# A change to a kernel

A Trainium2 kernel in Tile for eight cores. Each change is traced through the code before it is run; then its result is given, and at the end why.

## The inputs

From the reference program:

~~~python
kernel_name = 'mk_adj_resnorm_d2_adj_r2_7364a3'
~~~

The reference program's inputs, by name, type and shape, before any split over the cores:

~~~text
x: bfloat16 [16, 512, 512]
adj: bfloat16 [16, 512, 512]
L0_gnn_Wq: bfloat16 [512, 512]
L0_gnn_Wk: bfloat16 [512, 512]
L0_gnn_Wv: bfloat16 [512, 512]
L0_gnn_Wo: bfloat16 [512, 512]
L1_gnn_router_w: bfloat16 [512, 4]
L1_gnn_router_b: bfloat16 [4]
L1_gnn_expert_w: bfloat16 [4, 512, 512]
L1_gnn_bn_gamma: bfloat16 [4, 512]
L1_gnn_bn_beta: bfloat16 [4, 512]
~~~

## The kernel

This version passes the check below.

~~~python
import concourse.bass as bass
import concourse.replica_groups as rg
from concourse import mybir
from concourse.libnrt import PhysicalAddress
from concourse.masks import make_identity
AF = mybir.ActivationFunctionType
ALU = mybir.AluOpType
AX = mybir.AxisListType
F32 = mybir.dt.float32
BF = mybir.dt.bfloat16
U32 = mybir.dt.uint32
ENG = mybir.EngineType
NB = 2
D = 512
C = 4
H = 16
SCALE = 512 ** -0.5
EPS = 1e-5
ALL = ("core_a", "core_b", "hbm")
def input_shard_spec():
    return {"x": (ALL, None, None), "adj": (ALL, None, None)}
def _phys(logical):
    return PhysicalAddress.from_phys(rg.logical_to_physical_core_id(logical, 0))
def _mask(a, b):
    return rg.get_dma_mask_from_physical(a.phys, b.phys)
def kernel(tc, ins, outs):
    nc = tc.nc
    out = outs[0]
    x, adj = ins["x"], ins["adj"]
    PS = bass.MemoryType.PSUM
    from contextlib import ExitStack
    with ExitStack() as st:
        const = st.enter_context(tc.tile_pool(name="const", bufs=1))
        big = st.enter_context(tc.tile_pool(name="big", bufs=1))
        work = st.enter_context(tc.tile_pool(name="work", bufs=6))
        small = st.enter_context(tc.tile_pool(name="small", bufs=8))
        psum = st.enter_context(tc.tile_pool(name="psum", bufs=1, space=PS))
        n_ps = [0, 0, 0, 0]
        def at(bank_, shape, dt=F32):
            n_ps[0] += 1
            return psum.tile(shape, dt, name=f"ps{n_ps[0]}", offset=2048 * bank_)
        def slotS(shape):
            n_ps[1] += 1
            return at(2 * ((n_ps[1] - 1) % 3), shape)
        def mm(shape, dt=F32):
            n_ps[2] += 1
            return at(6 + (n_ps[2] - 1) % 2, shape, dt)
        def nat(ap):
            return ap.rearrange("(c p) d -> p c d", p=128)
        xn = [big.tile([128, C, D], BF, name=f"xn{b}") for b in range(NB)]
        WT = {k: const.tile([128, C, D], BF, name=f"WT_{k}") for k in "qkvo"}
        xT = [big.tile([128, C, D], BF, name=f"xT{b}", tag=f"xT{b}") for b in range(NB)]
        aT = [big.tile([128, C, D], BF, name=f"aT{b}") for b in range(NB)]
        Wd = {k: ins["L0_gnn_W" + k] for k in "qkvo"}
        W0 = {k: const.tile([128, D], BF, name=f"W0_{k}") for k in "qk"}
        for k in "qk":
            nc.sync.dma_start(out=W0[k][:], in_=Wd[k][0:128, :])
        nc.scalar.preload_act_table_set("natural_log_exp_and_others")
        nc.sync.dma_start_transpose(out=xT[0][:], in_=x[0])
        nc.sync.dma_start_transpose(out=aT[0][:], in_=adj[0])
        nc.sync.dma_start_transpose(out=WT["v"][:], in_=Wd["v"][:, :])
        for k in "qk":
            nc.sync.dma_start_transpose(out=WT[k][:, :, 128:], in_=Wd[k][128:, :])
        nc.sync.dma_start_transpose(out=xT[1][:], in_=x[1])
        nc.sync.dma_start_transpose(out=aT[1][:], in_=adj[1])
        nc.sync.dma_start_transpose(out=WT["o"][:], in_=Wd["o"][:, :])
        for b in range(NB):
            nc.sync.dma_start(out=xn[b][:], in_=nat(x[b]))
        ident = const.tile([128, 128], BF, name="ident")
        make_identity(nc, ident[:])
        ones = const.tile([128, D], BF, name="ones")
        nc.vector.memset(ones[:], 1.0)
        rw = const.tile([128, C, 4], BF, name="rw")
        rb = const.tile([128, 4], BF, name="rb")
        gb = const.tile([8, D], BF, name="gb")
        nc.sync.dma_start(out=rw[:], in_=ins["L1_gnn_router_w"].rearrange("(c p) e -> p c e", p=128))
        nc.sync.dma_start(
            out=rb[:], in_=ins["L1_gnn_router_b"].rearrange("(o e) -> o e", o=1).broadcast_to([128, 4]))
        nc.sync.dma_start(out=gb[0:4, :], in_=ins["L1_gnn_bn_gamma"][:, :])
        nc.sync.dma_start(out=gb[4:8, :], in_=ins["L1_gnn_bn_beta"][:, :])
        Wx = big.tile([128, 4, C, D], BF, name="Wx")
        nc.sync.dma_start(out=Wx[:], in_=ins["L1_gnn_expert_w"].rearrange("e (c p) k -> p e c k", p=128))
        iota = const.tile([128, 4], F32, name="iota")
        for e in range(4):
            nc.vector.memset(iota[:, e:e + 1], float(e))
        gbT = const.tile([128, C, 8], F32, name="gbT")
        E = [big.tile([128, C, D], BF, name=f"E{b}", tag=f"E{b}") for b in range(NB)]
        QT = [big.tile([128, C, D], BF, name=f"QT{b}", tag=f"QT{b}") for b in range(NB)]
        KT = [big.tile([128, C, D], BF, name=f"KT{b}", tag=f"KT{b}") for b in range(NB)]
        V = [big.tile([128, C, H, 33], BF, name=f"V{b}") for b in range(NB)]
        on = [big.tile([128, C, D], BF, name=f"on{b}", tag=f"on{b}") for b in range(NB)]
        rall = [const.tile([128, C, C, 4], F32, name=f"rall{b}") for b in range(NB)]
        for b in range(NB):
            nc.gpsimd.memset(V[b][:, :, :, 32:33], 1.0)
        oT = [big.tile([128, C, D], BF, name=f"oT{b}") for b in range(NB)]
        x1 = [big.tile([128, C, D], BF, name=f"x1_{b}", tag=f"QT{b}") for b in range(NB)]
        YT = [big.tile([128, C, D], BF, name=f"YT{b}", tag=f"xT{b}") for b in range(NB)]
        gT = [big.tile([128, C, D], BF, name=f"gT{b}", tag=f"on{b}") for b in range(NB)]
        NST, NCH = 8, 8
        idx2 = const.tile([128, NB], F32, name="idx2")
        every_i = const.tile([128, 8, NB], F32, name="every_i")
        every = const.tile([128, 8, NB * NST], F32, name="every")
        stat = const.tile([128, NB, NST], F32, name="stat")
        nc.vector.memset(stat[:], 0.0)
        acc = const.tile([128, C, 2], F32, name="acc")
        junk = const.tile([128, D], BF, name="junk")
        rwf = const.tile([128, C, 4], F32, name="rwf")
        sc8 = [const.tile([128, 8], F32, name=f"sc8{b}") for b in range(NB)]
        mi = [const.tile([128, 8], U32, name=f"mi{b}") for b in range(NB)]
        xr = [const.tile([128, C + 1, 4], F32, name=f"xr{b}") for b in range(NB)]
        ones_f = const.tile([128, 128], F32, name="ones_f")
        nc.gpsimd.memset(ones_f[:], 1.0)
        for b in range(NB):
            nc.vector.memset(sc8[b][:], -3.0e38)
        gsel = [const.tile([128, 2, C], F32, name=f"gsel{b}") for b in range(NB)]
        oneh = [const.tile([128, 4], F32, name=f"oneh{b}") for b in range(NB)]
        eps = const.tile([128, 1], F32, name="eps")
        nc.vector.memset(eps[:], EPS)
        warm = at(5, [128, D])
        for _ in range(5):
            nc.tensor.matmul(warm[:], ones[:, 0:128], ones[:], start=True, stop=True)
        mhalf = const.tile([128, 1], F32, name="mhalf")
        nc.vector.memset(mhalf[:], -0.5)
        mode = ["S"]
        post = ["v"]
        def bank(shape, dt=F32):
            if mode[0] == "S":
                n_ps[3] += 1
                return at((n_ps[3] - 1) % 5, shape, dt)
            return mm(shape, dt)
        def copy(eng, out, in_):
            if eng == "a":
                nc.scalar.copy(out=out, in_=in_)
            else:
                nc.vector.tensor_copy(out=out, in_=in_)
        pending = []
        def flush():
            while pending:
                pending.pop(0)[1]()
        def run(fn, *a):
            name = fn.__name__
            b = next((v for v in a if isinstance(v, int)), None)
            reads, writes = {
                "p_V": ([], ["V", b]), "emit_PV": ([["V", b]], ["on", b]),
                "t_o": ([["on", b]], ["oT", b]), "oproj": ([["oT", b]], None),
                "y_mm": ([], ["YT", b]), "yw": ([["YT", b]], None)}.get(name, ([], None)) if a else ([], None)
            if any(w in reads for w, _ in pending):
                flush()
            after = fn(*a)
            flush()
            if after is not None:
                pending.append((writes, after))
        def now(fn, *a):
            run(fn, *a)
            flush()
        def router_w():
            nc.gpsimd.tensor_scalar(out=rwf[:], in0=rw[:], scalar1=1.0 / 512, scalar2=None, op0=ALU.mult)
            for b in range(NB):
                nc.gpsimd.tensor_scalar(out=xr[b][:, C, :], in0=rb[:], scalar1=1.0 / 128, scalar2=None, op0=ALU.mult)
        def e_adj(b, kc):
            nc.scalar.activation(E[b][:, kc, :], aT[b][:, kc, :], AF.Exp, scale=2.0)
        def p_T(dst, w, b, g, eng="v"):
            ps = bank([128, D])
            for kc in range(C):
                nc.tensor.matmul(ps[:], WT[w][:, kc, g * 128:(g + 1) * 128], xT[b][:, kc, :],
                                 start=kc == 0, stop=kc == C - 1)
            return lambda: copy(eng, dst[:, g, :], ps[:])
        def p_V(b, mc):
            ps = bank([128, D])
            for kc in range(C):
                nc.tensor.matmul(ps[:], xT[b][:, kc, mc * 128:(mc + 1) * 128], WT["v"][:, kc, :],
                                 start=kc == 0, stop=kc == C - 1)
            return lambda: copy("v", V[b][:, mc, :, 0:32], ps[:].rearrange("p (h d) -> p h d", d=32))
        cnt = [0]
        S_of, P_of = {}, {}
        def emit_S(u):
            b, g, mc = u
            S_of[u] = [slotS([128, 2, D]) for _ in range(2)]
            for j in range(4):
                nc.tensor.matmul(S_of[u][j // 2][:, j % 2, :], KT[b][32 * j:32 * j + 32, g, mc * 128:(mc + 1) * 128],
                                 QT[b][32 * j:32 * j + 32, g, :], start=True, stop=True, tile_position=(32 * j, 0))
        def emit_exp(u):
            P_of[u] = work.tile([128, C, D], BF, name="P", bufs=7)
            for hf in range(2):
                nc.scalar.activation(P_of[u][:, 2 * hf:2 * hf + 2, :], S_of[u][hf][:], AF.Exp, scale=SCALE)
            del S_of[u]
        def emit_mult(u, hf):
            b, g, mc = u
            np_ = 1 + (mc + 1) % 2
            for eng, j0, j1 in ([(nc.vector, 2, 4)] if hf else [(nc.gpsimd, 0, np_), (nc.vector, np_, 2)]):
                if j0 == j1:
                    continue
                ebc = E[b][:, mc, :].rearrange("p (o n) -> p o n", o=1).broadcast_to([128, j1 - j0, D])
                eng.tensor_tensor(out=P_of[u][:, j0:j1, :], in0=P_of[u][:, j0:j1, :], in1=ebc, op=ALU.mult)
        def emit_PV(b, g, np_):
            os_ps = mm([128, 2, 4, 33])
            for i in range(2):
                for j in range(4):
                    n0 = (2 * np_ + i) * 128
                    for mc in range(C):
                        nc.tensor.matmul(os_ps[:, i, j, :], P_of[(b, g, mc)][:, j, n0:n0 + 128],
                                         V[b][:, mc, 4 * g + j, :], start=mc == 0, stop=mc == C - 1)
            def after():
                r = rall[b][:, g, 2 * np_:2 * np_ + 2, :]
                nc.vector.reciprocal(out=r, in_=os_ps[:, :, :, 32])
                nc.vector.tensor_tensor(
                    out=on[b][:, 2 * np_:2 * np_ + 2, g * 128:(g + 1) * 128].rearrange("p c (h d) -> p c h d", d=32),
                    in0=os_ps[:, :, :, 0:32],
                    in1=r.rearrange("p c (h o) -> p c h o", o=1).broadcast_to([128, 2, 4, 32]), op=ALU.mult)
            return after
        def t_o(b, g):
            tp = bank([128, D], BF)
            for c in range(C):
                nc.tensor.transpose(tp[:, c * 128:(c + 1) * 128], on[b][:, c, g * 128:(g + 1) * 128], ident[:])
            return lambda: copy("v", oT[b][:, g, :], tp[:])
        def ln_bn(src):
            s6 = small.tile([128, 6], F32, name="s6")
            nc.vector.bn_stats(out=s6[:], in_=src)
            mv = small.tile([128, 2], F32, name="mv")
            nc.vector.bn_aggr(out=mv[:], in_=s6[:])
            return mv
        def ln_rs(mv):
            r = small.tile([128, 1], F32, name="rs")
            nc.scalar.activation(r[:], mv[:, 1:2], AF.Ln, bias=eps[:])
            nc.scalar.activation(r[:], r[:], AF.Exp, scale=-0.5)
            return mv, r
        def ln_rs_p(mv):
            v = small.tile([128, 1], F32, name="ve")
            nc.gpsimd.tensor_scalar(out=v[:], in0=mv[:, 1:2], scalar1=EPS, scalar2=None, op0=ALU.add)
            r = small.tile([128, 1], F32, name="rp")
            nc.gpsimd.tensor_tensor(out=r[:], in0=v[:], in1=mhalf[:], op=ALU.pow)
            return mv, r
        def neg_mean_p(mvr):
            nm = small.tile([128, 1], F32, name="nmp")
            nc.gpsimd.tensor_scalar(out=nm[:], in0=mvr[0][:, 0:1], scalar1=mvr[1][:], scalar2=-1.0, op0=ALU.mult,
                                    op1=ALU.mult)
            return nm
        def ln_apply(dst, src, mvr):
            mv, r = mvr
            nc.vector.tensor_scalar(out=dst, in0=src, scalar1=mv[:, 0:1], scalar2=r[:], op0=ALU.subtract,
                                    op1=ALU.mult)
        z_of = {}
        def oproj(b, c):
            ps = bank([128, D])
            direct = post[0] == "a"
            if direct:
                nc.tensor.matmul(ps[:], ident[:], xn[b][:, c, :], start=True, stop=False)
            for g in range(C):
                nc.tensor.matmul(ps[:], oT[b][:, g, c * 128:(c + 1) * 128], WT["o"][:, g, :],
                                 start=g == 0 and not direct, stop=g == C - 1)
            def after():
                if direct:
                    z_of[b, c] = ps, ln_bn(ps[:])
                else:
                    z = work.tile([128, D], BF, name="z", bufs=4)
                    nc.vector.tensor_tensor(out=z[:], in0=ps[:], in1=xn[b][:, c, :], op=ALU.add)
                    z_of[b, c] = z, ln_bn(z[:])
            return after
        def x1_rs(b, c):
            z, mv = z_of[b, c]
            z_of[b, c] = z, ln_rs(mv)
        def ln_apply_act(dst, src, mvr):
            mv, r = mvr
            nm = small.tile([128, 1], F32, name="nm")
            nc.vector.scalar_tensor_tensor(out=nm[:], in0=mv[:, 0:1], scalar=-1.0, in1=r[:], op0=ALU.mult,
                                           op1=ALU.mult)
            nc.scalar.activation(dst, src, AF.Identity, scale=r[:], bias=nm[:])
        def x1_apply(b, c):
            z, mvr = z_of.pop((b, c))
            (ln_apply_act if post[0] == "a" else ln_apply)(x1[b][:, c, :], z[:], mvr)
        xm_of, rv_of = {}, {}
        def xm_mm(b, c):
            if c == 0:
                xm_of[b] = mm([128, C])
            for kc in range(C):
                nc.tensor.matmul(xm_of[b][:, kc:kc + 1], x1[b][:, c, kc * 128:(kc + 1) * 128], ones[:, 0:1],
                                 start=c == 0 and kc == 0, stop=c == C - 1, skip_group_check=True)
        def xr_mult(b):
            nc.vector.tensor_tensor(
                out=xr[b][:, 0:C, :], in0=rwf[:],
                in1=xm_of[b][:].rearrange("p (c o) -> p c o", o=1).broadcast_to([128, C, 4]), op=ALU.mult)
        def r1(b):
            for c in range(C):
                xm_mm(b, c)
            return lambda: xr_mult(b)
        def r2(b):
            sc_ps = mm([128, C + 1, 4])
            nc.tensor.matmul(sc_ps[:].rearrange("p c e -> p (c e)"), ones_f[:],
                             xr[b][:].rearrange("p c e -> p (c e)"), start=True, stop=True)
            def after():
                nc.vector.tensor_reduce(out=sc8[b][:, 0:4], in_=sc_ps[:].rearrange("p c e -> p e c"), axis=AX.X,
                                        op=ALU.add)
                mx = small.tile([128, 8], F32, name="mx")
                nc.vector.max(out=mx[:], in_=sc8[b][:])
                nc.vector.max_index(out=mi[b][:], in_max=mx[:], in_values=sc8[b][:])
            return after
        def r3(b):
            idx = idx2[:, b:b + 1]
            nc.vector.tensor_copy(out=idx, in_=mi[b][:, 0:1])
            nc.vector.tensor_scalar(out=oneh[b][:], in0=iota[:], scalar1=idx, scalar2=None, op0=ALU.is_equal)
            ohb = oneh[b][:].rearrange("p (o e) -> p o e", o=1).broadcast_to([128, 2 * C, 4])
            ga = small.tile([128, 2 * C, 4], F32, name="ga")
            nc.vector.tensor_tensor(out=ga[:], in0=gbT[:].rearrange("p c (t e) -> p (c t) e", t=2), in1=ohb,
                                    op=ALU.mult)
            nc.vector.tensor_reduce(out=gsel[b][:].rearrange("p t c -> p c t"),
                                    in_=ga[:].rearrange("p (c t) e -> p c t e", t=2), axis=AX.X, op=ALU.add)
        def y_mm(b, kc):
            ps = bank([128, D])
            for c in range(C):
                nc.tensor.matmul(ps[:], x1[b][:, c, kc * 128:(kc + 1) * 128], aT[b][:, c, :],
                                 start=c == 0, stop=c == C - 1)
            return lambda: copy(post[0], YT[b][:, kc, :], ps[:])
        def yw(b, k):
            if k == 0:
                rv_of[b] = nc.tensor.value_load(mi[b][0:1, 0:1], min_val=0, max_val=3)
            ps = at((6, 7, 4, 5)[k], [128, D]) if b else bank([128, D])
            parts = ((0, 256), (256, 512)) if b and k == C - 1 else ((0, 512),)
            for n0, n1 in parts:
                for dc in range(C):
                    w = Wx[:, bass.ds(rv_of[b], 1), dc, k * 128:(k + 1) * 128].rearrange("p o k -> p (o k)")
                    nc.tensor.matmul(ps[:, n0:n1], w, YT[b][:, dc, n0:n1], start=dc == 0, stop=dc == C - 1)
            def after():
                if b == 0:
                    nc.scalar.activation(gT[b][:, k, :], ps[:], AF.Identity, accum_out=acc[:, k, 0:1])
                    return
                s6 = small.tile([128, 2, 6], F32, name="s62")[:, 0:len(parts), :]
                for i, (n0, n1) in enumerate(parts):
                    nc.vector.bn_stats(out=s6[:, i, :], in_=ps[:, n0:n1])
                mean, var = stat[:, b, 2 * k:2 * k + 1], stat[:, b, 2 * k + 1:2 * k + 2]
                nc.vector.bn_aggr(out=stat[:, b, 2 * k:2 * k + 2], in_=s6)
                nc.vector.scalar_tensor_tensor(out=var, in0=mean, scalar=mean, in1=var, op0=ALU.mult, op1=ALU.add)
                nc.scalar.copy(out=gT[b][:, k, :], in_=ps[:])
            return after
        def t_gb():
            tpg = bank([128, C, 8], BF)
            for kc in range(C):
                nc.tensor.transpose(tpg[:, kc, :], gb[:, kc * 128:(kc + 1) * 128], ident[0:8, 0:8])
            nc.vector.tensor_copy(out=gbT[:], in_=tpg[:])
        jobs, chain = [], []
        done_at = {}
        def job(due, cost, fn, *a):
            jobs.append((due, cost, fn, a))
        def link(name, cost, deps, fn, *a):
            chain.append((name, cost, deps, fn, a))
        def next_link(slot):
            for n, (name, cost, deps, fn, a) in enumerate(chain):
                if all(d in done_at and slot >= done_at[d] + gap for d, gap in deps):
                    del chain[n]
                    run(fn, *a)
                    done_at[name] = slot
                    return cost
            return None
        def pour(slot, budget):
            while budget > 0:
                cost = next_link(slot)
                if cost is None:
                    if not jobs:
                        break
                    _, cost, fn, a = jobs.pop(0)
                    run(fn, *a)
                budget -= cost
            return budget
        def pour_due(due):
            while any(d <= due for d, *_ in jobs):
                _, _, fn, a = jobs.pop(0)
                run(fn, *a)
        TC, MC = 0.35, 1.06
        QKV = {"q": QT, "k": KT}
        job(4, MC, p_V, 0, 0)
        for g in range(1, C):
            for i, k in enumerate("qk"):
                job(4 * g - 3 + i, MC, p_T, QKV[k][0], k, 0, g)
                if g == 1:
                    job(4, MC, p_V, 0, 1 + i)
            if g == 1:
                job(4, MC, p_V, 0, 3)
        for k in "qk":
            job(13, MC, p_T, QKV[k][1], k, 1, 0)
        for i in range(C):
            job(14 + i, 0, e_adj, 1, i)
            job(19, MC, p_V, 1, i)
        for g in range(1, C):
            for k in "qk":
                job(13 + 4 * g, MC, p_T, QKV[k][1], k, 1, g)
        job(20, 0.1, t_gb)
        job(20, 0, router_w)
        for c in range(C):
            link(f"o{c}", MC, [("t3", 1)] + ([(f"o{c - 1}", 2)] if c else []), oproj, 0, c)
            link(f"rs{c}", 0, [(f"o{c}", 1)], x1_rs, 0, c)
            link(f"ap{c}", 0, [(f"rs{c}", 1)], x1_apply, 0, c)
        link("r1", 0.6, [(f"ap{c}", 1) for c in range(C)], r1, 0)
        link("r2", 0.1, [("r1", 1)], r2, 0)
        for kc in range(C):
            link(f"y{kc}", MC, [("r1", 0)] if kc < 2 else [("post", 0)], y_mm, 0, kc)
        link("r3", 0, [("r2", 1)], r3, 0)
        chain.sort(key=lambda l: l[1])
        units = [(b, g, mc) for b in range(NB) for g in range(C) for mc in range(C)]
        with tc.manual_schedule(engines={ENG.PE, ENG.Activation, ENG.DVE, ENG.Pool}):
            for k in "qk":
                tw = mm([128, C, 128], BF)
                for kc in range(C):
                    nc.tensor.transpose(tw[:, kc, :], W0[k][:, kc * 128:(kc + 1) * 128], ident[:])
                copy("v", WT[k][:, :, 0:128], tw[:])
            for _ in range(3):
                nc.tensor.matmul(warm[:], ones[:, 0:128], ones[:], start=True, stop=True)
            now(p_T, QT[0], "q", 0, 0, "a")
            now(p_T, KT[0], "k", 0, 0, "v")
            mode[0] = "M"
            emit_S(units[0])
            emit_exp(units[0])
            e_adj(0, 0)
            pv = []
            credit = 0.0
            held = []
            for i, u in enumerate(units):
                b, g, mc = u
                pour_due(i)
                if i + 1 < len(units):
                    if i % 4 == 3:
                        flush()
                    emit_S(units[i + 1])
                    emit_exp(units[i + 1])
                    if i + 1 < C:
                        e_adj(0, i + 1)
                flush()
                emit_mult(u, 0)
                credit = min(credit, 0) + 1.55
                jobs[0:0] = [h for _, h in held if _ <= i]
                held = [(d, h) for d, h in held if d > i]
                if pv:
                    credit = pour(i, credit - 1.2) + 1.2
                    emit_mult(u, 1)
                    pb, pg, ph = pv.pop(0)
                    run(emit_PV, pb, pg, ph)
                    credit -= 0.8
                    if ph == 1:
                        if pb == 0 and pg < C - 1:
                            flush()
                            for c in range(C):
                                nc.sync.dma_start_transpose(out=oT[0][:, pg:pg + 1, c * 128:(c + 1) * 128],
                                                            in_=on[0][:, c, pg * 128:(pg + 1) * 128])
                        else:
                            if pb == 0:
                                done_at["t3"] = i + 1
                            held.append((i + (1 if pb == 0 else 2), (99, TC, t_o, (pb, pg))))
                    credit = pour(i, credit)
                else:
                    credit = pour(i, credit - 0.8) + 0.8
                    emit_mult(u, 1)
                    credit = pour(i, credit)
                if mc == C - 1:
                    pv += [(b, g, 0), (b, g, 1)]
            flush()
            for _, (_, _, fn, a) in held:
                run(fn, *a)
            assert not jobs, jobs
            b = 1
            mode[0], post[0] = "P", "a"
            assert n_ps[1] % 3 == 1
            zp = [at(2 + c, [128, D])[:] for c in range(C)]
            def z_part(c):
                nc.tensor.matmul(zp[c], ident[:], xn[b][:, c, :], start=True, stop=False)
                for g in range(C - 1):
                    nc.tensor.matmul(zp[c], oT[b][:, g, c * 128:(c + 1) * 128], WT["o"][:, g, :],
                                     start=False, stop=False)
            for c in range(2):
                z_part(c)
            while next_link(i + 1) is not None or any(l[0] == "r3" for l in chain):
                i += 1
            assert [l[0] for l in chain] == ["y2", "y3"], chain
            z_part(2)
            for p in pv:
                run(emit_PV, *p)
            flush()
            z_part(3)
            run(t_o, b, C - 1)
            run(y_mm, 0, 2)
            run(y_mm, 0, 3)
            for c in range(C):
                nc.tensor.matmul(zp[c], oT[b][:, C - 1, c * 128:(c + 1) * 128], WT["o"][:, C - 1, :],
                                 start=False, stop=True)
            now(yw, 0, 0)
            s6s, mvr = {}, {}
            def bn(c):
                s6s[c] = small.tile([128, 6], F32, name="s6")
                nc.vector.bn_stats(out=s6s[c][:], in_=zp[c])
            def aggr(c):
                mv = small.tile([128, 2], F32, name="mv")
                nc.vector.bn_aggr(out=mv[:], in_=s6s[c][:])
                mvr[c] = ln_rs_p(mv)
            def x1_act(c):
                nc.scalar.activation(x1[b][:, c, :], zp[c], AF.Identity, scale=mvr[c][1][:],
                                     bias=neg_mean_p(mvr[c])[:])
            bn(0)
            aggr(0)
            x1_act(0)
            bn(1)
            bn(2)
            aggr(1)
            bn(3)
            aggr(2)
            ln_apply(x1[b][:, 1, :], zp[1], mvr[1])
            aggr(3)
            now(yw, 0, 1)
            x1_act(2)
            ln_apply(x1[b][:, 3, :], zp[3], mvr[3])
            y4 = [at(kc, [128, D]) for kc in range(2)]
            def y1_mm(c, kcs):
                for kc in kcs:
                    nc.tensor.matmul(y4[kc][:], x1[b][:, c, kc * 128:(kc + 1) * 128], aT[b][:, c, :],
                                     start=c == 0, stop=c == C - 1)
            xm_mm(b, 0)
            y1_mm(0, (0, 1))
            now(yw, 0, 2)
            y4 += [at(kc, [128, D]) for kc in range(2, C)]
            y1_mm(0, (2, 3))
            for c in range(1, C):
                xm_mm(b, c)
                y1_mm(c, range(C))
            xr_mult(b)
            copy("a", YT[b][:, 0, :], y4[0][:])
            copy("v", YT[b][:, 1, :], y4[1][:])
            copy("a", YT[b][:, 2, :], y4[2][:])
            now(r2, b)
            copy("a", YT[b][:, 3, :], y4[3][:])
            now(yw, 0, 3)
            r3(b)
            for k in range(C):
                nc.scalar.activation(junk[:], gT[0][:, k, :], AF.Square, accum_out=acc[:, k, 1:2])
            nc.vector.tensor_scalar(out=stat[:, 0, 0:8], in0=acc[:].rearrange("p c t -> p (c t)"), scalar1=1.0 / 512,
                                    scalar2=None, op0=ALU.mult)
            nc.gpsimd.tensor_tensor(out=every_i[:, 0, 0:1], in0=rall[1][:, C - 1, C - 1, 3:4], in1=oneh[0][:, 0:1],
                                    op=ALU.mult)
            nc.gpsimd.tensor_copy(out=every[:, 0, 0:1], in_=every_i[:, 0, 0:1])
        def x1_pre(ps, i):
            for k in range(C):
                nc.tensor.matmul(ps[:, k * 128:(k + 1) * 128], ident[:], x1[i // C][:, i % C, k * 128:(k + 1) * 128],
                                 start=k == 0, stop=False, skip_group_check=True)
        groups = [list(range(8))]
        w = const.tile([128, NB, 16], F32, name="w")
        with tc.collective(replica_groups=groups, shared_outs=[every_i[:], every[:]], sems=2) as cc:
            inc = cc.remote_dma_broadcast_einops(every_i[:], idx2[:], remote_sem=cc.sems[0],
                                                 repeat="R p f -> S p R f")
            cc.wait_inc(cc.sems[0], inc, acquire=[every_i[:]])
            with tc.manual_schedule(engines={ENG.PE, ENG.Activation, ENG.DVE}):
                mode[0] = "P"
                for k in range(C):
                    now(yw, 1, k)
                z3 = [at(i, [128, D])[:] for i in range(4)]
                for i in range(4):
                    x1_pre(z3[i], i)
                dummy = at(7, [128, D])
                for _ in range(8):
                    nc.tensor.matmul(dummy[:], ones[:, 0:128], ones[:], start=True, stop=True)
                for i in range(4, 6):
                    z3.append(at(i, [128, D])[:])
                    x1_pre(z3[i], i)
                wc = small.tile([128, NB], F32, name="wc")
                nc.vector.tensor_tensor(
                    out=w[:],
                    in0=every_i[:].rearrange("p r b -> p (r b)").rearrange(
                        "p (o s) -> p o s", o=1).broadcast_to([128, NB, 16]),
                    in1=idx2[:].rearrange("p (b o) -> p b o", o=1).broadcast_to([128, NB, 16]),
                    op=ALU.is_equal)
                nc.vector.tensor_reduce(out=wc[:], in_=w[:], axis=AX.X, op=ALU.add)
                nc.vector.tensor_scalar(out=wc[:], in0=wc[:], scalar1=1.0, scalar2=None, op0=ALU.max)
                nc.vector.reciprocal(out=wc[:], in_=wc[:])
                nc.vector.tensor_tensor(
                    out=w[:], in0=w[:], op=ALU.mult,
                    in1=wc[:].rearrange("p (q o) -> p q o", o=1).broadcast_to([128, NB, 16]))
            inc = cc.remote_dma_broadcast_einops(every[:], stat[:].rearrange("p b f -> p (b f)"),
                                                 remote_sem=cc.sems[1], repeat="R p f -> S p R f")
            cc.wait_inc(cc.sems[1], inc, acquire=[every[:]])
        fint = [big.tile([128, C, D], BF, name=f"fin{b}", tag=f"KT{b}") for b in range(NB)]
        fin = [fint[i // C][:, i % C, :] for i in range(NCH)]
        recv = [big.tile([128, 7, D], BF, name=f"recv{i}") for i in range(NCH)]
        yT = [big.tile([128, C, D], BF, name=f"yT{b}", tag=f"E{b}") for b in range(NB)]
        ev = every[:].rearrange("p r (b f) -> p (r b) f", b=NB)
        AA = [const.tile([128, C], F32, name=f"AA{b}") for b in range(NB)]
        BB = [const.tile([128, C], F32, name=f"BB{b}") for b in range(NB)]
        sm = [const.tile([128, C, 2], F32, name=f"sm{b}") for b in range(NB)]
        va_of = {}
        def norm_1(b):
            pr = small.tile([128, 16, 8], F32, name="pr", bufs=2)
            nc.vector.tensor_tensor(
                out=pr[:], in0=ev, in1=w[:, b, :].rearrange("p (s o) -> p s o", o=1).broadcast_to([128, 16, 8]),
                op=ALU.mult)
            nc.vector.tensor_reduce(out=sm[b][:].rearrange("p k t -> p (k t)"), in_=pr[:].rearrange("p s k -> p k s"),
                                    axis=AX.X, op=ALU.add)
        def norm_2(b):
            va_of[b] = va = small.tile([128, C], F32, name="va")
            nc.vector.tensor_tensor(out=va[:], in0=sm[b][:, :, 0], in1=sm[b][:, :, 0], op=ALU.mult)
            nc.vector.tensor_tensor(out=va[:], in0=sm[b][:, :, 1], in1=va[:], op=ALU.subtract)
        def norm_3(b):
            va = va_of[b]
            nc.scalar.activation(va[:], va[:], AF.Ln, bias=eps[:])
            nc.scalar.activation(va[:], va[:], AF.Exp, scale=-0.5)
            nc.vector.tensor_tensor(out=AA[b][:], in0=va[:], in1=gsel[b][:, 0, :], op=ALU.mult)
        def norm_b(b, eng):
            va = small.tile([128, C], F32, name="vb")
            eng.tensor_tensor(out=va[:], in0=sm[b][:, :, 0], in1=AA[b][:], op=ALU.mult)
            eng.tensor_tensor(out=BB[b][:], in0=gsel[b][:, 1, :], in1=va[:], op=ALU.subtract)
        def relu_act(b, k, n0, n1):
            nc.scalar.activation(yT[b][:, k, n0:n1], gT[b][:, k, n0:n1], AF.Relu,
                                 scale=AA[b][:, k:k + 1], bias=BB[b][:, k:k + 1])
        def z_mm(i):
            b, c = divmod(i, C)
            if i < 6:
                ps = z3[i]
            else:
                ps = at(i, [128, D])[:]
                x1_pre(ps, i)
            for k in range(C):
                nc.tensor.matmul(ps[:, k * 128:(k + 1) * 128], yT[b][:, k, c * 128:(c + 1) * 128], ident[:],
                                 start=False, stop=True, skip_group_check=True)
            return ps
        def relu_dve(b, ks, n0, n1):
            for k in ks:
                nc.vector.tensor_scalar(out=yT[b][:, k, n0:n1], in0=gT[b][:, k, n0:n1], scalar1=sm[b][:, k, 0:1],
                                        scalar2=AA[b][:, k:k + 1], op0=ALU.subtract, op1=ALU.mult)
            for k in ks:
                nc.vector.tensor_scalar(out=yT[b][:, k, n0:n1], in0=yT[b][:, k, n0:n1],
                                        scalar1=gsel[b][:, 1, k:k + 1], scalar2=0.0, op0=ALU.add, op1=ALU.max)
        st_of = {}
        def stats3(i):
            ps = z_mm(i)
            st_of[i] = ps, (ln_rs if i else ln_rs_p)(ln_bn(ps))
        def apply3(i):
            ln_apply(fin[i], *st_of.pop(i))
        with tc.manual_schedule(engines={ENG.PE, ENG.Activation, ENG.DVE, ENG.Pool}):
            norm_1(0)
            norm_2(0)
            norm_3(0)
            norm_b(0, nc.gpsimd)
            relu_dve(0, (0, 1, 2), 0, 128)
            relu_act(0, 3, 0, 128)
            for k in range(C):
                relu_act(0, k, 128, 256)
            norm_1(1)
            stats3(0)
            norm_2(1)
            for k in range(2):
                relu_act(0, k, 256, 512)
            stats3(1)
            apply3(0)
            for k in range(2, C):
                relu_act(0, k, 256, 512)
            norm_3(1)
            apply3(1)
            norm_b(1, nc.vector)
            stats3(2)
            stats3(3)
            for k in range(C):
                relu_act(1, k, 0, 512)
            apply3(2)
            apply3(3)
            stats3(4)
            for i in range(4, NCH):
                if i + 1 < NCH:
                    stats3(i + 1)
                apply3(i)
        ov = out.rearrange("(r b) (c p) d -> b c p r d", b=NB, p=128)
        with tc.collective(replica_groups=groups, shared_outs=[r[:] for r in recv], sems=NCH) as cc:
            for arm in tc.SwitchCoreId([ENG.Pool, ENG.SP], n=128):
                r = arm.logical % 8
                root = arm.logical - r
                dst = _phys(root)
                if r == 0:
                    cc.wait_entry_barrier(synchronizes=[])
                    n_inc = sum(_mask(_phys(root + s), dst).bit_count() for s in range(1, 8))
                    def own(i):
                        b, c = divmod(i, C)
                        nc.sync.dma_start(out=ov[b, c, :, 0, :], in_=fin[i])
                    own(0)
                    for i in range(NCH):
                        b, c = divmod(i, C)
                        if i + 1 < NCH:
                            own(i + 1)
                        cc.wait_inc(cc.sems[i], n_inc, acquire=[recv[i][:]])
                        nc.sync.dma_start(out=ov[b, c, :, 1:8, :], in_=recv[i][:])
                else:
                    for i in range(NCH):
                        cc.remote_dma(recv[i][:, r - 1, :], fin[i], remote_sem=cc.sems[i], pid=dst.pnc,
                                      routing_id=dst.rid, dma_engine_mask=_mask(arm.pa, dst))
~~~

## The check

Each version is built for the chip and then run in the instruction-level simulator with its race detector on. The run must end, and the outputs must be finite and agree with the reference within bounds. A version can fail by a data race, a semaphore race, a deadlock, NaN or inf, wrong values, a read of memory that it has not written, or a refusal by the build. The simulator fills memory that was never written with NaN and refuses most reads of bytes that still belong to an earlier tile. Tile gives a tile its slot at its first write; tiles of one tag take their slots in the order in which the code first writes them, while other ready work may be reordered; a deadlock over slots is found when the kernel is built. The race detector takes semaphore waits and drains, with what follows from them, as order. Queue order serves between TensorE's matmuls and transposes, except in the row-tile case below; on another engine it does not order a compute instruction's write after an earlier compute instruction's read, whatever the distance. It also counts as data races, when nothing orders them, two engines on one PSUM bank and 32-partition quadrant, reads included; two matmuls from different row tiles of one tiling mode into one bank and quadrant; and two Pool instructions in which different Q7 cores both read or both write the same 16 partitions, the cores being counted from each operand's start partition. A wait on an engine's compute instruction covers its earlier compute instructions. Most reads of SBUF or PSUM bytes last written under another tensor's name are refused, padding included.

## Change 1, to the kernel above

~~~diff
--- before.py
+++ after.py
@@ -385,14 +385,13 @@
         job(20, 0.1, t_gb)
         job(20, 0, router_w)
         for c in range(C):
-            link(f"o{c}", MC, [("t3", 1)] + ([(f"o{c - 1}", 2)] if c else []), oproj, 0, c)
+            link(f"o{c}", MC, [("t3", 1)] + ([(f"o{c - 1}", 2 - c % 2)] if c else []), oproj, 0, c)
             link(f"rs{c}", 0, [(f"o{c}", 1)], x1_rs, 0, c)
             link(f"ap{c}", 0, [(f"rs{c}", 1)], x1_apply, 0, c)
         link("r1", 0.6, [(f"ap{c}", 1) for c in range(C)], r1, 0)
         link("r2", 0.1, [("r1", 1)], r2, 0)
         for kc in range(C):
-            link(f"y{kc}", MC, [("r1", 0)] if kc < 2 else [("post", 0)], y_mm, 0, kc)
-        link("r3", 0, [("r2", 1)], r3, 0)
+            link(f"y{kc}", MC, [("r1", 0)], y_mm, 0, kc)
         chain.sort(key=lambda l: l[1])
         units = [(b, g, mc) for b in range(NB) for g in range(C) for mc in range(C)]
         with tc.manual_schedule(engines={ENG.PE, ENG.Activation, ENG.DVE, ENG.Pool}):
@@ -458,28 +457,32 @@
             mode[0], post[0] = "P", "a"
             assert n_ps[1] % 3 == 1
             zp = [at(2 + c, [128, D])[:] for c in range(C)]
-            def z_part(c):
-                nc.tensor.matmul(zp[c], ident[:], xn[b][:, c, :], start=True, stop=False)
-                for g in range(C - 1):
+            def z_part(c, g):
+                if g is None:
+                    nc.tensor.matmul(zp[c], ident[:], xn[b][:, c, :], start=True, stop=False)
+                else:
                     nc.tensor.matmul(zp[c], oT[b][:, g, c * 128:(c + 1) * 128], WT["o"][:, g, :],
-                                     start=False, stop=False)
+                                     start=False, stop=g == C - 1)
+            for c in range(C):
+                z_part(c, None)
+                z_part(c, 0)
+                z_part(c, 1)
+            while next_link(i + 1) is not None:
+                i += 1
+            assert not chain, chain
             for c in range(2):
-                z_part(c)
-            while next_link(i + 1) is not None or any(l[0] == "r3" for l in chain):
-                i += 1
-            assert [l[0] for l in chain] == ["y2", "y3"], chain
-            z_part(2)
+                z_part(c, 2)
             for p in pv:
                 run(emit_PV, *p)
             flush()
-            z_part(3)
+            for c in range(2, C):
+                z_part(c, 2)
             run(t_o, b, C - 1)
-            run(y_mm, 0, 2)
-            run(y_mm, 0, 3)
+            run(yw, 0, 0)
+            r3(0)
             for c in range(C):
-                nc.tensor.matmul(zp[c], oT[b][:, C - 1, c * 128:(c + 1) * 128], WT["o"][:, C - 1, :],
-                                 start=False, stop=True)
-            now(yw, 0, 0)
+                z_part(c, C - 1)
+            flush()
             s6s, mvr = {}, {}
             def bn(c):
                 s6s[c] = small.tile([128, 6], F32, name="s6")
~~~

### Trace

1. Hunks in order.
- Chain gap: `2 - c % 2` lets o1 follow o0 and o3 follow o2 after one slot. Touches the `z` tag (bufs=4), small tags, and mm banks 6/7.
- y links: all four now depend on `("r1", 0)`, and the r3 link is gone. Touches YT[0], banks 6/7 and the post-loop assert.
- z_part is split by g. Banks 2..5 are opened for all four c before the remaining chain, and g=2 and g=3 follow later.
- The tail calls `run(yw, 0, 0)` before `r3(0)` and before the g=3 matmuls, then `flush()`. It touches oT[1], mi[0], gbT, idx2, gsel[0], oneh[0], gT[0] and acc.

2. Does the chain reach r1 legally? `done_at["t3"] = i + 1` is set when (0,3) ph 1 is popped at i=17, giving 18, so o0 can run from slot 19. Up to there nothing changes. o1 can run at 20, o2 two slots after o1, o3 one after o2. x1_rs reads `z_of[b, c]`, which only oproj's `after` sets, and run() does not flush for x1_rs beforehand. The gap of 1 in `rs{c}` crosses the loop's `flush()` that follows emit_exp, so z_of exists. ap waits one more slot.

3. Are there enough `z` slots with denser oproj? Four z tiles exist in total for b=0 and bufs=4. s6, mv and rs have eight. No slot wait arises.

4. Can `assert not jobs, jobs` fire, since links are served before jobs and y2, y3 now consume budget inside the loop? `pour_due(20)` pops from the front while any job is due at 20. t_gb and router_w sit last in the original list with due 20, so every original job is gone at i=20. Only t_o jobs follow: (1,0) released at 23, (1,1) at 27, (1,2) at 31.

Credit at a slot's end stays above -1.06, because a pour starts only on a positive budget and costs at most 1.06, and a slot that does not pour loses too little to pass that. So a slot starts with 0.49 to 1.55, and o0 certainly runs at 19 (no pv there).

Low case, 0.49 at i=20: no pour, credit -0.31.
- i=21: 1.24, budget 0.04, rs0 and o1, ending -0.62.
- i=22: ap0, rs1.
- i=23: ap1, o2, then t_o(1,0), leaving 0.14.
- i=24: budget 0.35, rs2 and o3, ending -0.31.
- i=25: ap2, rs3. i=26: ap3.
- i=27: 0.75, r1 then y0, ending -0.11.
- i=28: 1.44, budget 0.24, r2 and y1, ending -0.52.
- i=29: 1.03, after PV 0.23, y2, ending -0.83.
- i=30: 0.72, second pour, y3, ending -0.34.
- i=31: 1.21, budget 0.41, t_o(1,2) leaves 0.06, then t_o(1,1).

Jobs and chain are empty, though with only 0.06 to spare.

5. A middle case, 0.81 at i=20: o1 at 20 (credit -1.05), nothing at 21, o2 at 22, o3 and t_o(1,0) at 23, rs3 at 24, ap3 at 25, r1 and y0 at 26, r2, y1 and y2 at 27, y3 at 29, t_o(1,1) at 30, t_o(1,2) at 31. At 0.8 exactly, o1 lands at 21 with more credit than the low case. Above 1.2, o1 runs in the first pour at 20, and 21 still has about 0.1. Neither is tighter than the low case, so the assert holds, and `assert not chain` holds also, the while loop at slot 32 being able to take any y left.

6. Are bytes ready for the early y_mm? y needs x1[0] for all c; r1's deps require every `ap{c}` a slot earlier. YT[0] shares tag xT0. The last readers of xT[0] are p_V(0,·) and p_T(0,·), all ahead of i=20, so YT[0] gets its slot without a cycle. `copy(post[0], ...)` is now evaluated in the loop as "v"; VectorE may read PSUM and write bf16 to SBUF.

7. Banks 6/7 alternate through mm. Can a third mm be taken before the first's reader is emitted? run() calls fn, then flush(), then appends its own after; when tile n+2 is written, the reader of n is already in the order. The r1 tile is read by xr_mult, flushed after the next fn. The total of mm calls before yw(0,0) is unchanged by moving y2 and y3, so later parity (xm_of[1], r2(1)) is as it was.

8. Opening banks 2..5 early. 64 slotS calls give the last unit banks 4/5 (call 63) and 0/1 (call 64); call 62 used 2/3. Their reader emit_exp(31) is emitted at i=30, before z_part. The zp writes follow that release, with no later reader of S. TensorE against ScalarE on these banks is ordered by Tile's dependencies.

9. Accumulation of zp[c]. `z_part(c, None)` has start=True, then g=0, 1, 2, 3 with start=False. The Trainium skill (PSUM) says first_mm clears written bits of its bank on the quadrants written; each c has its own bank, and PV, t_o, y and yw go to 6/7, so no other start lands in banks 2..5 meanwhile. All five terms are present for c=0,1 (g=2 before PV) and for c=2,3 (g=2 after PV).

10. Does each oT[1] slice exist when read? g=0 and g=1: t_o(1,0) and t_o(1,1) ran in the loop, and their copies are emitted by the `flush()` after it. g=2: t_o(1,2) ran at i=31, same flush. g=3: `run(t_o, b, C - 1)` leaves its copy pending; `run(yw, 0, 0)` emits matmuls and then `flush()`, which writes oT[1][:,3]. z_part(c, 3) comes after, so the copy precedes the read in traced order. t_o itself reads on[1], flushed explicitly after both PV calls.

11. yw(0,0) reads YT[0][:, 0..3]; y3's copy is flushed at the latest by the first tail emit_PV. value_load reads mi[0], written by r2's after in the loop. The acc/gT write is left pending until the final `flush()`, ahead of now(yw,0,1). gT[0] has tag on0; on[0]'s readers, t_o(0,3) and the DMA transposes, precede it and feed oproj.

12. `r3(0)` moved: it needs mi[0] and gbT (t_gb due at 20), and writes idx2[:,0], oneh[0], gsel[0]. Their first readers outside r3 are the Pool multiply by `oneh[0]`, the collective's idx2 broadcast, and the norm code, all later. `ga` gets a free small slot. It runs on VectorE between the oT copy and bn(0), with no dependency on later PE work, so the in-order queues form no cycle.

13. Weighing. No changed line drops a producer, and sums are the same in kind. The riskiest new access is z_part(c, 3) reading oT[1][:,3] with t_o's copy pending; the flush inside `run(yw, 0, 0)` closes it. Second is the job assert, which the low case clears by 0.06. The forecast is a pass.

Verdict before the run: it passes the check (chance of passing: 91 in 100).

### Result

The version passed the check.

## Why change 1 passed

A near version read memory that it had not written, or went out of bounds:

~~~text
concourse.bass_interp.WorkerFailure: Worker process crashed during simulation: 1 (exit code 1), 2 (exit code 1), 3 (exit code 1), 4 (exit code 1), 5 (exit code 1), 6 (exit code 1), 7 (exit code 1), 8 (exit code 1)
Worker 1 raised RuntimeError: Attempt to read data for sbuf tensor oT1_171 (id: 39) accessed memory that's uninitialized
(The other workers' errors are in this exception's `raised`, and on stderr.)
~~~

From that version to this one:

~~~diff
--- before.py
+++ after.py
@@ -479,8 +479,9 @@
                 z_part(c, 2)
             run(t_o, b, C - 1)
+            run(yw, 0, 0)
             r3(0)
             for c in range(C):
                 z_part(c, C - 1)
-            now(yw, 0, 0)
+            flush()
             s6s, mvr = {}, {}
             def bn(c):
~~~

The weakest place is the deferred copy of the last transpose. `run(t_o, b, C - 1)` emits only the PE transposes. Its `copy("v", oT[b][:, g, :], tp[:])` goes into `pending`, and `run` emits it only at a later `flush()`. `z_part` is called directly, so the `reads` check in `run` does not guard its read of `oT[b][:, 3, …]`. In this version `run(yw, 0, 0)` stands in between: after `fn(*a)` it calls `flush()`, so the copy is traced before `z_part(c, C - 1)`, and Tile derives the semaphore from that order.

The near version had only `r3(0)` there, also a direct call. The g = 3 matmuls were traced before any write of that slice, and `now(yw, 0, 0)` flushed too late. The message names `oT1_171` as uninitialized, which fits: of oT[1] only slice 3 was unwritten at that point. The rule that decides is the code's own `pending`/`flush` order; the check supplies the refusal of unwritten bytes. In the kernel before the change, `run(y_mm, 0, 2)` gave the same flush.

The other risk, `assert not jobs, jobs`, holds because the credits drain the list by i = 31.

On a chip. No chip run of this version is shown, and a pass in the simulator leaves that open.

The trace in hindsight. The forecast was right. Step 10 decided it, by naming the flush inside `run(yw, 0, 0)`; the near version's message confirms that line. One claim is false, though its conclusion stands: the "only 0.06 to spare" of step 4, repeated in step 13. The 0.06 is only what the first `pour` of slot 31 has left. That slot pops no PV, so `credit = pour(i, credit - 0.8) + 0.8` gives the 0.8 back and a second `pour` follows; the slot has 1.21 - 0.35 = 0.86 left when t_o(1,1) is due. Recounted: t3 is set to 18; the low case gives -0.31 at i=20, -0.62 at 21, -0.11 at 27, -0.52 at 28, -0.83 at 29, -0.34 at 30, then 0.41 - 0.35 = 0.06 at 31; 64 slotS calls end on banks 2, 4 and 0. Step 5 tests sample credits rather than the actual one; the pass settles that both asserts hold. No step rested on left-out lines.

To carry over. Where a helper defers its PSUM copy to a pending list, and an edit moves or removes the calls that flush it, check that a flush still stands between the deferring call and each direct read of the copy's destination.
